# A change to a kernel

A Trainium2 kernel in Tile for eight cores. Each change is traced through the code before it is run; then its result is given, and at the end why.

## The reference

~~~python
import numpy as np
import jax
import jax.numpy as jnp
def _softmax(x, axis=-1):
    return jax.nn.softmax(x, axis=axis)
def _gelu(x):
    return jax.nn.gelu(x, approximate=True)
def _silu(x):
    return jax.nn.silu(x)
def _sigmoid(x):
    return jax.nn.sigmoid(x)
def _layernorm(x, axis=-1, eps=1e-05):
    m = jnp.mean(x, axis=axis, keepdims=True)
    v = jnp.var(x, axis=axis, keepdims=True)
    return (x - m) / jnp.sqrt(v + eps)
def _scatter_add(tgt, idx, src, axis=0):
    return tgt.at[idx].add(src)
def _segment_sum(src, seg, n):
    return jax.ops.segment_sum(src, seg, n)
kernel_name = 'mk_prb_d1_jaxref_r8_713634'
def setup_float32(seed: int=0):
    np.random.seed(seed)
    _w = jnp.asarray
    def _L0_attn_setup():
        import math
        import jax, jax.numpy as jnp
        import numpy as np
        D_MODEL = 128
        N_HEADS = 16
        HEAD_DIM = D_MODEL // N_HEADS
        def build_rope_cache(seq_len, head_dim):
            half = head_dim // 2
            inv_freq = 1.0 / 10000.0 ** (jnp.arange(half, dtype=jnp.float32) / half)
            pos = jnp.arange(seq_len, dtype=jnp.float32)
            angles = jnp.outer(pos, inv_freq)
            return (jnp.cos(angles)[None, None], jnp.sin(angles)[None, None])
        def apply_rope(x, cos, sin):
            half = x.shape[-1] // 2
            x1, x2 = (x[..., :half], x[..., half:])
            return jnp.concatenate((x1 * cos - x2 * sin, x1 * sin + x2 * cos), axis=-1)
        key = jax.random.key(0)
        ks = jax.random.split(key, 5)
        B, S = (2, 256)
        bound = 1.0 / math.sqrt(D_MODEL)
        x = jax.random.normal(ks[0], (B, S, D_MODEL), dtype=jnp.float32)
        qkv_w = jax.random.uniform(ks[1], (3 * D_MODEL, D_MODEL), minval=-bound, maxval=bound, dtype=jnp.float32)
        qkv_b = jax.random.uniform(ks[2], (3 * D_MODEL,), minval=-bound, maxval=bound, dtype=jnp.float32)
        out_w = jax.random.uniform(ks[3], (D_MODEL, D_MODEL), minval=-bound, maxval=bound, dtype=jnp.float32)
        out_b = jax.random.uniform(ks[4], (D_MODEL,), minval=-bound, maxval=bound, dtype=jnp.float32)
        return {'x': x, 'qkv_w': qkv_w, 'qkv_b': qkv_b, 'out_w': out_w, 'out_b': out_b}
    _L0_attn_in = _L0_attn_setup()
    def _L0_ffn_setup():
        import jax, jax.numpy as jnp
        import numpy as np
        TOP_K = 2
        key = jax.random.key(0)
        ks = jax.random.split(key, 6)
        B, S, D, F, E = (2, 256, 128, 512, 8)
        sd = 1.0 / np.sqrt(D)
        sf = 1.0 / np.sqrt(F)
        return {'x': jax.random.normal(ks[0], (B, S, D), jnp.float32), 'gate_w': jax.random.normal(ks[1], (D, E), jnp.float32) * sd, 'w1': jax.random.normal(ks[2], (E, D, F), jnp.float32) * sd, 'b1': jax.random.normal(ks[3], (E, F), jnp.float32) * 0.01, 'w2': jax.random.normal(ks[4], (E, F, D), jnp.float32) * sf, 'b2': jax.random.normal(ks[5], (E, D), jnp.float32) * 0.01}
    _L0_ffn_in = _L0_ffn_setup()
    _d = {'L0_attn_x': _L0_attn_in['x'], 'L0_attn_qkv_w': _L0_attn_in['qkv_w'], 'L0_attn_qkv_b': _L0_attn_in['qkv_b'], 'L0_attn_out_w': _L0_attn_in['out_w'], 'L0_attn_out_b': _L0_attn_in['out_b'], 'L0_ffn_gate_w': _L0_ffn_in['gate_w'], 'L0_ffn_w1': _L0_ffn_in['w1'], 'L0_ffn_b1': _L0_ffn_in['b1'], 'L0_ffn_w2': _L0_ffn_in['w2'], 'L0_ffn_b2': _L0_ffn_in['b2']}
    _x0 = _d['L0_attn_x']
    _d['L0_attn_x'] = jax.random.normal(jax.random.fold_in(jax.random.key(0), 1), (8, 512, 128), dtype=_x0.dtype)
    del _x0
    return _d
def reference_float32(L0_attn_x, L0_attn_qkv_w, L0_attn_qkv_b, L0_attn_out_w, L0_attn_out_b, L0_ffn_gate_w, L0_ffn_w1, L0_ffn_b1, L0_ffn_w2, L0_ffn_b2):
    def _L0_attn_ref(x, qkv_w, qkv_b, out_w, out_b):
        import math
        import jax, jax.numpy as jnp
        import numpy as np
        D_MODEL = 128
        N_HEADS = 16
        HEAD_DIM = D_MODEL // N_HEADS
        def build_rope_cache(seq_len, head_dim):
            half = head_dim // 2
            inv_freq = 1.0 / 10000.0 ** (jnp.arange(half, dtype=jnp.float32) / half)
            pos = jnp.arange(seq_len, dtype=jnp.float32)
            angles = jnp.outer(pos, inv_freq)
            return (jnp.cos(angles)[None, None], jnp.sin(angles)[None, None])
        def apply_rope(x, cos, sin):
            half = x.shape[-1] // 2
            x1, x2 = (x[..., :half], x[..., half:])
            return jnp.concatenate((x1 * cos - x2 * sin, x1 * sin + x2 * cos), axis=-1)
        B, S, D = x.shape
        H, Hd = (N_HEADS, HEAD_DIM)
        qkv = x @ qkv_w.T + qkv_b
        qkv = qkv.reshape(B, S, 3, H, Hd).transpose(2, 0, 3, 1, 4)
        q, k, v = (qkv[0], qkv[1], qkv[2])
        cos, sin = build_rope_cache(S, Hd)
        q = apply_rope(q, cos, sin)
        k = apply_rope(k, cos, sin)
        scores = jnp.einsum('bhqd,bhkd->bhqk', q, k) / math.sqrt(Hd)
        causal = jnp.triu(jnp.ones((S, S), dtype=bool), k=1)
        scores = jnp.where(causal, jnp.finfo(scores.dtype).min, scores)
        attn = jax.nn.softmax(scores, axis=-1)
        out = jnp.einsum('bhqk,bhkd->bhqd', attn, v)
        out = out.transpose(0, 2, 1, 3).reshape(B, S, D)
        return out @ out_w.T + out_b
    def _L0_ffn_ref(x, gate_w, w1, b1, w2, b2):
        import jax, jax.numpy as jnp
        import numpy as np
        TOP_K = 2
        B, S, D = x.shape
        T = B * S
        xf = x.reshape(T, D)
        gate_scores = jax.nn.softmax(xf @ gate_w, axis=-1)
        topk_scores, topk_idx = jax.lax.top_k(gate_scores, TOP_K)
        topk_scores = topk_scores / jnp.sum(topk_scores, axis=-1, keepdims=True)
        h = jax.nn.gelu(jnp.einsum('td,edf->etf', xf, w1) + b1[:, None, :], approximate=False)
        y = jnp.einsum('etf,efd->etd', h, w2) + b2[:, None, :]
        tok = jnp.arange(T)
        y_sel = y[topk_idx.T, tok[None, :]]
        out = jnp.einsum('kt,ktd->td', topk_scores.T, y_sel)
        return out.reshape(B, S, D)
    x = L0_attn_x
    xn = _layernorm(x, axis=-1)
    x = x + _L0_attn_ref(xn, L0_attn_qkv_w, L0_attn_qkv_b, L0_attn_out_w, L0_attn_out_b) + _L0_ffn_ref(xn, L0_ffn_gate_w, L0_ffn_w1, L0_ffn_b1, L0_ffn_w2, L0_ffn_b2)
    return x
_drawn_inputs = setup_float32
def setup_float32(seed=0):
    import zlib
    import numpy as np
    out = dict(_drawn_inputs(seed))
    spreads = {}
    factors = {'L0_ffn_b1': 8.0, 'L0_ffn_b2': 8.0}
    for name, (base, spread) in spreads.items():
        noise = np.random.default_rng([zlib.crc32(name.encode()), seed]).standard_normal(out[name].shape)
        drawn = base * np.exp(spread * noise) if base else spread * noise
        out[name] = jnp.asarray(drawn.astype(out[name].dtype))
    for name, factor in factors.items():
        out[name] = (out[name] * factor).astype(out[name].dtype)
    return out
def setup_inputs():
    return {k: jnp.asarray(v).astype(jnp.bfloat16) for k, v in setup_float32(0).items()}
def reference(**inputs):
    out = reference_float32(**{k: v.astype(jnp.float32) for k, v in inputs.items()})
    return jax.tree.map(lambda v: v.astype(jnp.bfloat16), out)
~~~

## The kernel

This version passes the check below.

~~~python
import numpy as np
import ml_dtypes
from contextlib import ExitStack
from concourse import bass, mybir
from concourse.libnrt import PhysicalAddress, logical_to_physical_core_id
from concourse.replica_groups import get_dma_mask_from_physical
BF = mybir.dt.bfloat16
F32 = mybir.dt.float32
U32 = mybir.dt.uint32
ACT = mybir.ActivationFunctionType
ALU = mybir.AluOpType
ENG = mybir.EngineType
S, D, H, HD = 512, 128, 16, 8
E, F = 8, 512
NT = S // 128
CAP = 56
SAFE = 64.0
BIG = 3.0e38
A_ID, A_CS, A_END = 0, 256, 768
B_TRI, B_HM, B_I8, B_IS, B_CS, B_END = 0, 128, 640, 648, 1160, 1672
def input_shard_spec():
    return {"L0_attn_x": (("core_a", "core_b", "hbm"), None, None)}
def _tables():
    half = HD // 2
    inv = (1.0 / 10000.0 ** (np.arange(half, dtype=np.float32) / half)).astype(np.float32)
    ang = np.outer(np.arange(S, dtype=np.float32), inv)
    cs = np.zeros((128, 2, S), np.float32)
    for p in range(128):
        cs[p, 0] = np.cos(ang[:, p % 4])
        cs[p, 1] = np.sin(ang[:, p % 4]) * (-1.0 if p % 8 < 4 else 1.0)
    a = np.zeros((128, A_END), np.float32)
    a[:, 0:128] = np.eye(128)
    for p in range(128):
        a[p ^ 4, 128 + p] = 1.0
    a[:, A_CS:] = cs[:, :, 0:256].reshape(128, 512)
    b = np.zeros((128, B_END), np.float32)
    k = np.arange(128)[:, None]
    q = np.arange(128)[None, :]
    b[:, B_TRI : B_TRI + 128] = k <= q
    for p in range(128):
        j = (p % 32) // 8
        b[p, B_HM + j * 128 : B_HM + (j + 1) * 128] = 1.0
    b[:, B_I8 : B_I8 + 8] = np.arange(8)
    s = np.arange(1, 65)
    b[:, B_IS : B_IS + 512] = np.repeat(np.where(s <= CAP, s, -1), 8)
    b[:, B_CS:] = cs[:, :, 256:512].reshape(128, 512)
    return a.astype(ml_dtypes.bfloat16), b.astype(ml_dtypes.bfloat16)
def _head_blocks():
    p = np.arange(128)
    return (p[:, None] // HD == p[None, :] // HD).astype(ml_dtypes.bfloat16)
def _phys(logical, node):
    return PhysicalAddress.from_phys(logical_to_physical_core_id(logical, node), node_id=node)
def _to_rank0(arm):
    dst = _phys(arm.logical - arm.logical % 8, arm.node_id_4)
    return dict(
        pid=dst.pnc,
        routing_id=dst.rid,
        dma_engine_mask=get_dma_mask_from_physical(arm.pa.phys, dst.phys),
    )
def kernel(tc, ins, outs):
    nc = tc.nc
    x_d = ins["L0_attn_x"]
    qkvw_d, qkvb_d = ins["L0_attn_qkv_w"], ins["L0_attn_qkv_b"]
    ow_d, ob_d = ins["L0_attn_out_w"], ins["L0_attn_out_b"]
    gw_d = ins["L0_ffn_gate_w"]
    w1_d, b1_d, w2_d, b2_d = ins["L0_ffn_w1"], ins["L0_ffn_b1"], ins["L0_ffn_w2"], ins["L0_ffn_b2"]
    out = outs[0]
    a_np, b_np = _tables()
    a_d = nc.inline_tensor(a_np, name="ctab_a")
    b_d = nc.inline_tensor(b_np, name="ctab_b")
    blk_d = nc.inline_tensor(_head_blocks(), name="cblk")
    z_d = nc.inline_tensor(np.zeros((1, E * F), ml_dtypes.bfloat16), name="czero")
    with ExitStack() as es:
        P = es.enter_context(tc.sbuf_pool(name="per", bufs=1))
        W = es.enter_context(tc.sbuf_pool(name="work", bufs=3))
        PS = es.enter_context(tc.psum_pool(name="ps", bufs=1))
        PM = es.enter_context(tc.psum_pool(name="pm", bufs=1))
        turn = {"n": 0, "other": 1}
        def pair_of(n):
            return n % 3 if n < 7 else (n + 1) % 3
        def psS(shape=(128, 2, 512), dt=F32, pair=None):
            if pair is None:
                pair = pair_of(turn["n"])
                turn["n"] += 1
            return PS.tile(list(shape), dt, name=f"psS{pair}", tag=f"psS{pair}")
        def psX(shape=(128, 2, 512), dt=F32):
            turn["other"] = 3 - turn["other"]
            return psS(shape, dt, pair_of(turn["n"] + turn["other"]))
        bank = {"last": 0, "held": None}
        def psM(shape, dt=F32, hold=False, same=False):
            b = 1 - (bank["last"] if bank["held"] is None else bank["held"])
            b = bank["last"] if same else b
            bank["last"] = b
            if hold:
                bank["held"] = b
            return PM.tile(shape, dt, name=f"psM{b}", tag=f"psM{b}")
        mm = nc.tensor.matmul
        V = nc.vector
        PO = nc.gpsimd
        x_sb = P.tile([128, NT, D], BF, name="x_sb")
        xr = x_d[0, :, :].rearrange("(c p) d -> p c d", p=128)
        ta = P.tile([128, A_END], BF, name="ta")
        tb = P.tile([128, B_END], BF, name="tb")
        wq_sb = P.tile([128, 2, D], BF, name="wq_sb")
        wvo_sb = P.tile([128, 2, D], BF, name="wvo_sb")
        gw_sb = P.tile([128, E], BF, name="gw_sb")
        w1_sb = P.tile([128, E, F], BF, name="w1_sb")
        w2_sb = P.tile([128, E, 4, D], BF, name="w2_sb")
        bq = P.tile([128, D], BF, name="bq")
        wl = P.tile([128, E, F], BF, name="wl")
        w1m = P.tile([128, E, F], BF, name="w1m")
        b2b = P.tile([128, 4, D], BF, name="b2b")
        b2r = P.tile([128, D], BF, name="b2r")
        ob = P.tile([128, D], BF, name="ob")
        xo = P.tile([128, 3, D], F32, name="xo")
        x3 = P.tile([64, 2, D], BF, name="x3")
        xo3 = P.tile([64, 2, D], F32, name="xo3")
        warm = P.tile([128, 512], BF, name="warm")
        blk = P.tile([128, 128], BF, name="blk")
        es.enter_context(tc.manual_schedule(engines={ENG.PE, ENG.Activation, ENG.DVE, ENG.SP, ENG.Pool}))
        nc.scalar.preload_act_table_set("natural_log_exp_and_others")
        V.memset(bq[:], 0.0)
        V.memset(warm[:], 0.0)
        nc.sync.dma_start(out=x_sb[:, 0:2, :], in_=xr[:, 0:2, :])
        nc.scalar.dma_start(out=ta[:], in_=a_d[:])
        nc.sync.dma_start(out=wq_sb[:], in_=qkvw_d[0:256, :].rearrange("(t p) d -> p t d", p=128))
        PO.dma_start(out=x_sb[:, 2:4, :], in_=xr[:, 2:4, :])
        nc.sync.dma_start(out=bq[0:6:2, :], in_=qkvb_d[:].rearrange("(t d) -> t d", t=3))
        bsrc = qkvb_d[:].rearrange("(t h f i) -> t h f i", t=3, f=2, i=4)
        bdst = bq[1:5:2, :].rearrange("p (h f i) -> p h f i", f=2, i=4)
        nc.scalar.dma_start(out=bdst[:, :, 0, :], in_=bsrc[0:2, :, 1, :])
        nc.scalar.dma_start(out=bdst[:, :, 1, :], in_=bsrc[0:2, :, 0, :])
        PO.dma_start(out=gw_sb[:], in_=gw_d[:, :])
        nc.sync.dma_start(out=tb[:], in_=b_d[:])
        nc.sync.dma_start(out=wvo_sb[:, 0, :], in_=qkvw_d[256:384, :])
        nc.sync.dma_start(out=wvo_sb[:, 1, :], in_=ow_d[:, :])
        eps = P.tile([128, 1], F32, name="eps")
        V.memset(eps[:], 1e-5)
        V.memset(b2r[:], 0.0)
        ones_mat = P.tile([128, 128], BF, name="ones_mat")
        V.memset(ones_mat[:], 1.0)
        vp = P.tile([128, NT, H, 9], BF, name="vp")
        PO.memset(vp[:], 1.0)
        PO.dma_start(out=blk[:], in_=blk_d[:])
        PO.dma_start(out=ob[:], in_=ob_d[:].unsqueeze(0).broadcast_to([128, D]))
        PO.dma_start(out=b2r[0:8, :], in_=b2_d[:, :])
        gatep = P.tile([128, NT, 8], BF, name="gatep")
        PO.dma_start(out=x3[:], in_=x_d[0, 384:512, :].rearrange("(p j) d -> p j d", j=2))
        nc.sync.dma_start(out=w1_sb[0:127, :, :], in_=w1_d[:, 0:127, :].rearrange("e d f -> d e f"))
        nc.sync.dma_start(out=w1_sb[127:128, :, :], in_=b1_d[:, :].unsqueeze(0))
        nc.sync.dma_start(out=wl[127:128, :, :].rearrange("p e f -> p (e f)"), in_=z_d[:])
        nc.sync.dma_start(out=wl[0:127, :, :], in_=w1_d[:, 127, :].unsqueeze(0).broadcast_to([127, E, F]))
        for p in range(2):
            nc.sync.dma_start(
                out=b2b[p * 64 : p * 64 + 64, :, :],
                in_=b2_d[:, :].rearrange("(e p) d -> p e d", p=2)[p : p + 1].broadcast_to([64, 4, D]),
            )
        nc.sync.dma_start(out=w2_sb[:], in_=w2_d[:, :, :].rearrange("e (c f) d -> f e c d", f=128))
        ident = ta[:, 0:128]
        idperm = ta[:, 0:256]
        csA = ta[:, A_CS:A_END].rearrange("p (s n) -> p s n", s=2)
        csB = tb[:, B_CS:B_END].rearrange("p (s n) -> p s n", s=2)
        tri = tb[:, B_TRI : B_TRI + 128]
        hmask = tb[:, B_HM : B_HM + 512].rearrange("p (j n) -> p j n", j=4)
        iota8 = tb[:, B_I8 : B_I8 + 8]
        iotas = tb[:, B_IS : B_IS + 512].rearrange("p (s e) -> p s e", e=8)
        pwarm = psM([128, 512])
        for _ in range(6):
            mm(pwarm[:], lhsT=warm[:, 0:128], rhs=warm[:], start=True, stop=True)
        st6 = P.tile([128, NT, 6], F32, name="st6")
        mv = P.tile([128, NT, 2], F32, name="mv")
        lnv = P.tile([128, NT], F32, name="lnv")
        rstd = P.tile([128, NT], F32, name="rstd")
        xn = P.tile([128, NT, D], BF, name="xn")
        xnT = P.tile([128, S], BF, name="xnT")
        xT = P.tile([128, S], BF, name="xT")
        wqk = P.tile([128, 2, 2, 128], BF, name="wqk")
        wvo = P.tile([128, 2, 128], BF, name="wvo")
        wvT, woT = wvo[:, 0, :], wvo[:, 1, :]
        def stats(c0):
            for c in (c0, c0 + 1):
                V.bn_stats(st6[:, c, :], x_sb[:, c, :])
            for c in (c0, c0 + 1):
                V.bn_aggr(mv[:, c, :], st6[:, c, :])
        def rst(c0):
            nc.scalar.activation(lnv[:, c0 : c0 + 2], mv[:, c0 : c0 + 2, 1], ACT.Ln, bias=eps[:])
            nc.scalar.activation(rstd[:, c0 : c0 + 2], lnv[:, c0 : c0 + 2], ACT.Exp, scale=-0.5)
        def norm(c0):
            for c in (c0, c0 + 1):
                V.tensor_scalar(
                    xn[:, c, :], x_sb[:, c, :], mv[:, c, 0:1], rstd[:, c : c + 1], op0=ALU.subtract, op1=ALU.mult
                )
        def trans(c0, src, dst, copy):
            px = psM([128, 2, 128], BF)
            for c in range(2):
                nc.tensor.transpose(px[:, c, :], src[:, c0 + c, :], ident)
            copy(dst[:, c0 * 128 : c0 * 128 + 256], px[:].rearrange("p c t -> p (c t)"))
        rot = P.tile([128, 2, S], BF, name="rot")
        qm = P.tile([128, 4, S], BF, name="qm")
        kT = rot[:, 1, :]
        def qk_bias(ts, pq4=None):
            if pq4 is None:
                pq4 = psS()[:].rearrange("p t (s n) -> p t s n", s=2)
            for t in ts:
                mm(
                    pq4[:, t, :, :],
                    lhsT=bq[:],
                    rhs=ident[:, 2 * t : 2 * t + 2].unsqueeze(2).broadcast_to([128, 2, 256]),
                    start=True,
                    stop=False,
                    skip_group_check=True,
                )
            return pq4
        def qk(c0, pq4):
            n0 = c0 * 128
            for t in range(2):
                for s in range(2):
                    mm(
                        pq4[:, t, s, :],
                        lhsT=wqk[:, t, s, :],
                        rhs=xnT[:, n0 : n0 + 256],
                        start=False,
                        stop=(s == 1),
                        skip_group_check=True,
                    )
            return pq4
        def rope_mul(c0, pq4, lo, n):
            c = csA if c0 == 0 else csB
            tt = W.tile([128, 2, 2, n], BF, name="tt")
            V.tensor_tensor(
                tt[:],
                pq4[:, :, :, lo : lo + n],
                c[:, :, lo : lo + n].unsqueeze(1).broadcast_to([128, 2, 2, n]),
                op=ALU.mult,
            )
            return tt
        def rope_add(c0, tt, lo, n, mid=lambda: None, eng=V):
            o = c0 * 128 + lo
            eng.tensor_tensor(rot[:, :, o : o + n], tt[:, :, 0, :], tt[:, :, 1, :], op=ALU.add)
            mid()
            eng.tensor_tensor(
                qm[:, :, o : o + n],
                rot[:, 0, o : o + n].unsqueeze(1).broadcast_to([128, 4, n]),
                hmask,
                op=ALU.mult,
            )
        def rope(c0, pq4, lo, n):
            rope_add(c0, rope_mul(c0, pq4, lo, n), lo, n)
        def vproj(c0, same=False):
            pv = psM([128, 4, 128], same=same)
            for c in range(2):
                n0 = (c0 + c) * 128
                mm(pv[:, c, :], lhsT=xnT[:, n0 : n0 + 128], rhs=wvT, start=True, stop=False)
                mm(pv[:, c, :], lhsT=ident[:, 4:5].broadcast_to([128, 128]), rhs=bq[:], start=False, stop=True)
            return pv
        def vcopy(c0, pv):
            V.tensor_copy(vp[:, c0 : c0 + 2, :, 0:8], pv[:, 0:2, :].rearrange("p c (h d) -> p c h d", d=8))
        scale = 1.0 / float(np.sqrt(HD))
        aT = P.tile([128, NT, 128], BF, name="aT")
        po_of = {}
        pend = []
        def keep_warm(o, first):
            mm(o, lhsT=warm[:, 0:128], rhs=warm[:, 0 : o.shape[-1]], start=first, stop=first, skip_group_check=True)
        def busy(n, cols=512):
            ps = psS()
            for _ in range(n):
                keep_warm(ps[:, 0, 0:cols], True)
            return ps
        def score_mm(qb, kb, gp, ps=None):
            ps = ps or psS()
            for gi in range(2):
                g = gp * 2 + gi
                mm(
                    ps[:, gi, :].rearrange("p (j q) -> p j q", j=4),
                    lhsT=kT[32 * g : 32 * g + 32, kb * 128 : (kb + 1) * 128],
                    rhs=qm[32 * g : 32 * g + 32, :, qb * 128 : (qb + 1) * 128],
                    start=True,
                    stop=True,
                )
            return ps
        def expo(qb, kb, gp, ps):
            pT = W.tile([128, 8, 128], BF, name="pT", bufs=8)
            nc.scalar.activation(pT[:], ps[:].rearrange("p g (j q) -> p (g j) q", j=4), ACT.Exp, scale=scale)
            if kb == qb:
                PO.affine_select(
                    pT[:],
                    pT[:],
                    pattern=[[0, 8], [1, 128]],
                    base=0,
                    channel_multiplier=-1,
                    compare_op=ALU.is_ge,
                    fill=0.0,
                )
            pend.append((qb, kb, gp, pT))
        def score(qb, kb, gp, ps=None):
            expo(qb, kb, gp, score_mm(qb, kb, gp, ps))
        def score2(qb, kb):
            pss = [score_mm(qb, kb, gp) for gp in range(2)]
            for gp in range(2):
                expo(qb, kb, gp, pss[gp])
        def open_po(qb, dummies=0):
            pb = psM([128, 512], hold=True)
            po_of[qb] = [pb[:, 0 : H * 9].rearrange("p (h d) -> p h d", d=9), 0, pb]
            for _ in range(dummies):
                keep_warm(pb[:], True)
        def av(n=1, dummies=0):
            for _ in range(n):
                qb, kb, gp, pT = pend.pop(0)
                if qb not in po_of:
                    open_po(qb)
                po, done, pb = po_of[qb]
                total = (qb + 1) * 2
                for hh in range(8):
                    mm(
                        po[:, gp * 8 + hh, :],
                        lhsT=pT[:, hh, :],
                        rhs=vp[:, kb, gp * 8 + hh, :],
                        start=(done == 0 and hh == 0),
                        stop=(done == total - 1 and hh == 7),
                        skip_group_check=True,
                    )
                po_of[qb][1] += 1
                for _ in range(dummies):
                    keep_warm(pb[:, 144:512], False)
        def finish(qb, mid=lambda: None):
            po = po_of[qb][0]
            bank["held"] = None
            rec = W.tile([128, H], F32, name="rec")
            V.reciprocal(rec[:], po[:, :, 8])
            mid()
            at = W.tile([128, H, 8], BF, name="at")
            V.tensor_tensor(at[:], po[:, :, 0:8], rec[:].unsqueeze(2).broadcast_to([128, H, 8]), op=ALU.mult)
            return at
        def finish_t(qb, at):
            pat = psM([128, 128], BF)
            nc.tensor.transpose(pat[:], at[:].rearrange("p h d -> p (h d)"), ident)
            V.tensor_copy(aT[:, qb, :], pat[:])
        gm = P.tile([128, 2, 128], BF, name="gm")
        chk = P.tile([1, 2], F32, name="chk")
        flag = P.tile([1, 2], mybir.dt.int32, name="flag")
        limit = SAFE / ((D + 1) * scale)
        def gram(pg):
            for t in range(2):
                mm(pg[:, t, :], lhsT=wqk[:, t, 0, :], rhs=wqk[:, t, 0, :], start=True, stop=False)
                mm(pg[:, t, :], lhsT=bq[:], rhs=bq[:], start=False, stop=True)
        def check_scores_mm(pc):
            for t in range(2):
                mm(
                    pc[:, t * H : (t + 1) * H],
                    lhsT=gm[:, t, :],
                    rhs=blk[:].rearrange("p (h d) -> p h d", d=HD)[:, :, 0],
                    start=True,
                    stop=True,
                    skip_group_check=True,
                )
        def check_cells(pc):
            V.tensor_reduce(chk[:, 0:1], pc, axis=mybir.AxisListType.X, op=ALU.max)
            yield
            V.tensor_scalar(flag[:, 0:1], chk[:, 0:1], CAP + 0.5, None, op0=ALU.is_gt)
        stats(0)
        rst(0)
        pw = psS()
        trans(0, x_sb, xT, nc.scalar.copy)
        for t in range(2):
            mm(pw[:, 0, t * 256 : (t + 1) * 256], lhsT=wq_sb[:, t, :], rhs=idperm, start=True, stop=True)
        norm(0)
        nc.scalar.copy(wqk[:].rearrange("p t s d -> p (t s d)"), pw[:, 0, :])
        pqA = qk_bias((0,))
        trans(0, xn, xnT, V.tensor_copy)
        qk_bias((1,), pqA)
        stats(2)
        qk(0, pqA)
        rst(2)
        rope(0, pqA, 0, 128)
        for t in range(2):
            mm(pw[:, 1, t * 128 : (t + 1) * 128], lhsT=wvo_sb[:, t, :], rhs=ident, start=True, stop=True)
        gram(pw[:, 1, 256:512].rearrange("p (t n) -> p t n", t=2))
        nc.scalar.copy(wvo[:].rearrange("p t d -> p (t d)"), pw[:, 1, 0:256])
        nc.scalar.activation(gm[:].rearrange("p t n -> p (t n)"), pw[:, 1, 256:512], ACT.Abs)
        trans(2, x_sb, xT, nc.scalar.copy)
        psg = psM([128, 512])
        psg8 = psg[:, 0 : (NT + 1) * 8].rearrange("p (c e) -> p c e", e=8)
        keep_warm(psg[:, 64:512], True)
        score2(0, 0)
        norm(2)
        ropeA = rope_mul(0, pqA, 128, 128)
        trans(2, xn, xnT, V.tensor_copy)
        for c in range(NT):
            mm(psg8[:, c, :], lhsT=xT[:, c * 128 : (c + 1) * 128], rhs=gw_sb[:], start=True, stop=True)
        mm(psg8[:, NT, :], lhsT=ones_mat[:], rhs=gw_sb[:], start=True, stop=True)
        lg = P.tile([128, NT, 8], F32, name="lg")
        sgw = P.tile([128, 8], F32, name="sgw")
        rope_add(0, ropeA, 128, 128, lambda: V.tensor_copy(sgw[:], psg8[:, NT, :]))
        pqB = qk_bias((0, 1))
        pvA = vproj(0, same=True)
        score2(1, 1)
        qk(2, pqB)
        V.tensor_tensor(
            lg[:],
            sgw[:].unsqueeze(1).broadcast_to([128, NT, 8]),
            mv[:, :, 0:1].broadcast_to([128, NT, 8]),
            op=ALU.mult,
        )
        vcopy(0, pvA)
        V.tensor_tensor(lg[:], psg8[:, 0:NT, :], lg[:], op=ALU.subtract)
        m8 = P.tile([128, NT, 8], F32, name="m8")
        i8 = P.tile([128, NT, 8], U32, name="i8")
        for c in range(NT):
            V.max(m8[:, c, :], lg[:, c, :])
        for c in range(NT):
            V.max_index(i8[:, c, :], m8[:, c, :], lg[:, c, :])
        ropeB0 = rope_mul(2, pqB, 0, 128)
        ropeB1 = rope_mul(2, pqB, 128, 128)
        PO.memset(xn[:, :, 127:128], 1.0)
        dd = P.tile([128, NT], F32, name="dd")
        idf = P.tile([128, NT, 2], F32, name="idf")
        eq = P.tile([128, NT, 2, 8], F32, name="eq")
        sel = P.tile([128, 2 * NT, 8], BF, name="sel")
        ed = P.tile([128, NT], F32, name="ed")
        gw12 = P.tile([128, NT, 2], F32, name="gw12")
        pos = P.tile([128, NT, 8], BF, name="pos")
        G = P.tile([128, NT, 64, 8], BF, name="G")
        Gw = P.tile([128, NT, 8, 64], BF, name="Gw")
        xgT = P.tile([128, E, NT, CAP], BF, name="xgT")
        def fold(e, eng=V):
            eng.tensor_tensor(w1m[:, e, :], w1_sb[:, e, :], wl[:, e, :], op=ALU.subtract)
        pvB = vproj(2)
        check_scores_mm(pvB[:, 2, 0:32])
        score(1, 0, 0)
        def diffs():
            V.tensor_tensor(dd[:], m8[:, :, 1], m8[:, :, 0], op=ALU.subtract)
            V.tensor_copy(idf[:], i8[:, :, 0:2])
            V.tensor_scalar(
                sel[:, NT:, :].rearrange("p c e -> p (c e)"), pvB[:, 2, 0:32], limit, 64.0, op0=ALU.is_gt, op1=ALU.mult
            )
        rope_add(2, ropeB0, 0, 128, diffs)
        open_po(0, 1)
        score(1, 0, 1, busy(1, 256))
        av(2)
        def picks():
            V.tensor_tensor(dd[:], dd[:], rstd[:], op=ALU.mult)
            V.tensor_tensor(
                eq[:],
                iota8.unsqueeze(1).unsqueeze(1).broadcast_to([128, NT, 2, 8]),
                idf[:].unsqueeze(3).broadcast_to([128, NT, 2, 8]),
                op=ALU.is_equal,
            )
        rope_add(2, ropeB1, 128, 128, eng=PO)
        score(2, 2, 0, busy(1, 256))
        picks()
        V.tensor_tensor(sel[:, 0:NT, :], eq[:, :, 0, :], eq[:, :, 1, :], op=ALU.add)
        vcopy(2, pvB)
        nc.scalar.activation(ed[:], dd[:], ACT.Exp)
        ps221 = busy(1)
        pp = psM([128, 128])
        mm(pp[:, 0:32], lhsT=tri, rhs=sel[:, 0:NT, :].rearrange("p c e -> p (c e)"), start=True, stop=True)
        mm(pp[0:1, 32:96], lhsT=ones_mat[:, 0:1], rhs=sel[:].rearrange("p c e -> p (c e)"), start=True, stop=True)
        score(2, 2, 1, ps221)
        at0 = finish(0)
        V.tensor_tensor(
            pos[:].rearrange("p c e -> p (c e)"),
            pp[:, 0:32],
            sel[:, 0:NT, :].rearrange("p c e -> p (c e)"),
            op=ALU.mult,
        )
        def onehot(c):
            V.tensor_tensor(
                G[:, c, :, :], iotas, pos[:, c, :].unsqueeze(1).broadcast_to([128, 64, 8]), op=ALU.is_equal
            )
        def weigh(eng, c):
            eng.tensor_tensor(
                Gw[:, c, :, :],
                G[:, c, :, :].rearrange("p s e -> p e s"),
                gatep[:, c, :].unsqueeze(2).broadcast_to([128, 8, 64]),
                op=ALU.mult,
            )
        pxg_of = {}
        def gather_mm(c):
            pxg = pxg_of[c] = psM([128, 64 * 8])
            mm(
                pxg[:, 0 : CAP * 8],
                lhsT=xn[:, c, :],
                rhs=G[:, c, 0:CAP, :].rearrange("p s e -> p (s e)"),
                start=True,
                stop=True,
            )
        def gather_copy(c):
            V.tensor_copy(
                xgT[:, :, c, :].rearrange("p e s -> p s e"),
                pxg_of[c][:, 0 : CAP * 8].rearrange("p (s e) -> p s e", e=8),
            )
        GT = P.tile([128, NT, 4, 128], BF, name="GT")
        ysb = P.tile([128, 4, NT, D], BF, name="ysb")
        hT = P.tile([128, E, 4 * NT * CAP + 8], BF, name="hT")
        PO.memset(hT[:, :, 4 * NT * CAP :], 0.0)
        def pairs(o, tok, rhs, start, stop):
            for j in range(2):
                mm(o[:, j, :], lhsT=tok[:, j::2], rhs=rhs, start=start, stop=stop, skip_group_check=True)
        def all_experts(x_add, pos):
            gres = P.tile([128, NT, 8], F32, name="gres")
            V.tensor_scalar(gres[:], pos[:], CAP + 0.5, None, op0=ALU.is_gt)
            V.tensor_tensor(gres[:], gres[:], gatep[:], op=ALU.mult)
            V.memset(x_add[:], 0.0)
            xa = P.tile([128, S], BF, name="xa")
            px = psX([128, NT, 128], BF)
            for c in range(NT):
                nc.tensor.transpose(px[:, c, :], xn[:, c, :], ident)
            V.tensor_copy(xa[:], px[:].rearrange("p c t -> p (c t)"))
            hs = P.tile([128, 4, S], BF, name="hs")
            w1s = P.tile([128, E, F], BF, name="w1s")
            V.tensor_tensor(w1s[:], w1_sb[:], wl[:], op=ALU.subtract)
            w1c = w1s[:].rearrange("p e (f n) -> p (e f) n", f=4)
            with tc.For_i(0, E, 1) as e:
                with tc.For_i(0, 4, 1) as f:
                    ph = psX()
                    mm(ph[:, 0, :], lhsT=w1c[:, bass.ds(e * 4 + f, 1), :], rhs=xa[:], start=True, stop=True)
                    nc.scalar.activation(hs[:, bass.ds(f, 1), :], ph[:, 0:1, :], ACT.Gelu)
                with tc.For_i(0, NT, 1) as c:
                    py = psX([128, D])
                    for f in range(4):
                        mm(
                            py[:],
                            lhsT=hs[:, f, bass.ds(c * 128, 128)],
                            rhs=w2_sb[:, bass.ds(e, 1), f, :],
                            start=(f == 0),
                            stop=False,
                        )
                    mm(
                        py[:],
                        lhsT=ident[:, bass.ds(e, 1)].broadcast_to([128, 128]),
                        rhs=b2r[:],
                        start=False,
                        stop=True,
                    )
                    yg = W.tile([128, 1, D], F32, name="yg", bufs=2)
                    V.tensor_tensor(
                        yg[:],
                        py[:].unsqueeze(1),
                        gres[:, bass.ds(c, 1), bass.ds(e, 1)].broadcast_to([128, 1, D]),
                        op=ALU.mult,
                    )
                    V.tensor_tensor(x_add[:, bass.ds(c, 1), :], x_add[:, bass.ds(c, 1), :], yg[:], op=ALU.add)
            V.tensor_tensor(xo[:], xo[:], x_add[:, 0:3, :], op=ALU.add)
            xb = P.tile([128, D], BF, name="xb")
            V.tensor_copy(xb[:], x_add[:, 3, :])
            px = psX([64, 2, D])
            pairs(px, ident, xb[:], True, True)
            V.tensor_tensor(xo3[:], xo3[:], px[:], op=ALU.add)
        def safe_attention(x_add):
            neg = P.tile([128, 128], BF, name="neg")
            V.tensor_scalar(neg[:], tri, -1.0, BIG, op0=ALU.add, op1=ALU.mult)
            cm = P.tile([128, NT, S], BF, name="cm")
            V.memset(cm[:], -BIG)
            pn = psX([128, 128], BF)
            nc.tensor.transpose(pn[:], neg[:], ident)
            for qb in range(NT):
                V.tensor_copy(cm[:, qb, qb * 128 : (qb + 1) * 128], pn[:])
                if qb:
                    V.memset(cm[:, qb, 0 : qb * 128], 0.0)
            qh = P.tile([128, S], BF, name="qh")
            asl = P.tile([128, NT, H, HD], BF, name="asl")
            hcol = blk[:].rearrange("p (h d) -> p h d", d=HD)
            with tc.For_i(0, H, 1) as h:
                V.tensor_tensor(qh[:], rot[:, 0, :], hcol[:, bass.ds(h, 1), 0].broadcast_to([128, S]), op=ALU.mult)
                with tc.For_i(0, NT, 1) as qb:
                    sc = psX()
                    mm(sc[:, 0, :], lhsT=qh[:, bass.ds(qb * 128, 128)], rhs=kT, start=True, stop=True)
                    ss = W.tile([128, 1, S], F32, name="ss", bufs=2)
                    V.tensor_tensor(ss[:], sc[:, 0:1, :], cm[:, bass.ds(qb, 1), :], op=ALU.add)
                    nm = W.tile([128, 2], F32, name="nm", bufs=2)
                    V.tensor_reduce(nm[:, 0:1], ss[:], axis=mybir.AxisListType.XY, op=ALU.max)
                    V.tensor_scalar(nm[:, 0:1], nm[:, 0:1], -scale, None, op0=ALU.mult)
                    pe = W.tile([128, NT, 128], BF, name="pe", bufs=2)
                    nc.scalar.activation(
                        pe[:].rearrange("p c n -> p (c n)"), ss[:, 0, :], ACT.Exp, scale=scale, bias=nm[:, 0:1]
                    )
                    pt = psX([128, NT, 128], BF)
                    for c in range(NT):
                        nc.tensor.transpose(pt[:, c, :], pe[:, c, :], ident)
                    pts = W.tile([128, NT, 128], BF, name="pts", bufs=2)
                    V.tensor_copy(pts[:], pt[:])
                    po = psX([128, 9])
                    for c in range(NT):
                        mm(
                            po[:],
                            lhsT=pts[:, c, :],
                            rhs=vp[:, c, bass.ds(h, 1), :],
                            start=(c == 0),
                            stop=(c == NT - 1),
                        )
                    V.reciprocal(nm[:, 1:2], po[:, 8:9])
                    V.tensor_tensor(
                        asl[:, bass.ds(qb, 1), bass.ds(h, 1), :].rearrange("p a b d -> p (a b) d"),
                        po[:, 0:8].unsqueeze(1),
                        nm[:, 1:2].unsqueeze(2).broadcast_to([128, 1, 8]),
                        op=ALU.mult,
                    )
            for qb in range(NT):
                pt = psX([128, 128], BF)
                nc.tensor.transpose(pt[:], asl[:, qb, :, :].rearrange("p h d -> p (h d)"), ident)
                V.tensor_copy(qh[:, qb * 128 : (qb + 1) * 128], pt[:])
                if qb == 3:
                    pf = psX([64, 2, D])
                    pairs(pf, qh[:, 384:512], woT, True, True)
                    V.tensor_tensor(xo3[:], pf[:], xo3[:], op=ALU.add)
                else:
                    pf = psX([128, D])
                    mm(pf[:], lhsT=qh[:, qb * 128 : (qb + 1) * 128], rhs=woT, start=True, stop=True)
                    V.tensor_tensor(xo[:, qb, :], pf[:], xo[:, qb, :], op=ALU.add)
            for at in (at0, at1):
                V.memset(at[:], 0.0)
            for _, _, _, pT in pend:
                V.memset(pT[:], 1.0)
            V.memset(vp[:, :, :, 0:8], 0.0)
            V.memset(qm[:, :, 384:512], 0.0)
        def up(e, ph=None):
            ph = ph or psS()
            phr = ph[:].rearrange("p a (f n) -> p (a f) n", f=2)[:, :, 0 : NT * CAP]
            for fc in range(4):
                mm(
                    phr[:, fc, :],
                    lhsT=w1m[:, e, fc * 128 : (fc + 1) * 128],
                    rhs=xgT[:, e, :, :].rearrange("p c s -> p (c s)"),
                    start=True,
                    stop=True,
                )
            nc.scalar.activation(
                hT[:, e, 0 : 4 * NT * CAP].rearrange("p (f n) -> p f n", f=4), phr, ACT.Gelu
            )
        def down_mm(e2, cp):
            py = psM([128, 2, D])
            for ci in range(2):
                c = cp * 2 + ci
                for fc in range(4):
                    for p in range(2):
                        lo = fc * NT * CAP + c * CAP
                        mm(
                            py[p * 64 : p * 64 + 64, ci, :],
                            lhsT=hT[:, e2 * 2 + p, lo : lo + 64],
                            rhs=w2_sb[:, e2 * 2 + p, fc, :],
                            start=(fc == 0),
                            stop=(fc == 3),
                        )
            return py
        def down_copy(e2, cp, py):
            V.tensor_tensor(
                ysb[:, e2, cp * 2 : cp * 2 + 2, :],
                py[:],
                b2b[:, e2, :].unsqueeze(1).broadcast_to([128, 2, D]),
                op=ALU.add,
            )
        def down(e2, cp):
            down_copy(e2, cp, down_mm(e2, cp))
        def scat_mm(cp):
            pgt = psM([128, 2, 4, 128], BF)
            for ci in range(2):
                c = cp * 2 + ci
                for e2 in range(4):
                    nc.tensor.transpose(
                        pgt[:, ci, e2, :], Gw[:, c, 2 * e2 : 2 * e2 + 2, :].rearrange("p e s -> p (e s)"), ident
                    )
            return pgt
        def scat_copy(cp, pgt):
            V.tensor_copy(GT[:, cp * 2 : cp * 2 + 2, :, :], pgt[:])
        def scat(cp):
            scat_copy(cp, scat_mm(cp))
        score(2, 0, 0, busy(1))
        av(2)
        onehot(0)
        cells = check_cells(pp[0:1, 32:96])
        next(cells)
        gather_mm(0)
        score(2, 0, 1)
        onehot(1)
        for _ in cells:
            pass
        V.tensor_scalar(dd[:], ed[:], 1.0, None, op0=ALU.add)
        onehot(2)
        gather_copy(0)
        score(2, 1, 0)
        ps211 = busy(1)
        gather_mm(1)
        V.reciprocal(gw12[:, :, 0], dd[:])
        V.tensor_tensor(gw12[:, :, 1], gw12[:, :, 0], ed[:], op=ALU.mult)
        onehot(3)
        av(2)
        gather_copy(1)
        keep_warm(ps211[:, 0, :], True)
        score(2, 1, 1, ps211)
        gather_mm(2)
        at1 = finish(1)
        gather_copy(2)
        gather_mm(3)
        gather_copy(3)
        fold(0, PO)
        fold(1, PO)
        PO.tensor_tensor(eq[:], eq[:], gw12[:].unsqueeze(3).broadcast_to([128, NT, 2, 8]), op=ALU.mult)
        PO.tensor_tensor(gatep[:], eq[:, :, 0, :], eq[:, :, 1, :], op=ALU.add)
        PO.tensor_tensor(xo[:], x_sb[:, 0:3, :], ob[:].unsqueeze(1).broadcast_to([128, 3, D]), op=ALU.add)
        PO.tensor_tensor(xo3[:], x3[:], ob[0:64, :].unsqueeze(1).broadcast_to([64, 2, D]), op=ALU.add)
        need = nc.values_load(
            flag[0:1, 0:1], min_val=0, max_val=1, skip_runtime_bounds_check_because="written as a comparison result"
        )
        with tc.If(need > 0):
            x_add = P.tile([128, NT, D], F32, name="x_add")
            pc = psX([128, 32])
            mm(
                pc[0:1, :],
                lhsT=ones_mat[:, 0:1],
                rhs=sel[:, NT:, :].rearrange("p c e -> p (c e)"),
                start=True,
                stop=True,
            )
            V.tensor_reduce(chk[:, 1:2], pc[0:1, :], axis=mybir.AxisListType.X, op=ALU.max)
            V.tensor_scalar(flag[:, 1:2], chk[:, 1:2], 0.5, None, op0=ALU.is_gt)
            unsafe = nc.values_load(
                flag[0:1, 1:2], min_val=0, max_val=1, skip_runtime_bounds_check_because="written as a comparison result"
            )
            all_experts(x_add, pos)
            with tc.If(unsafe > 0):
                safe_attention(x_add)
        for c in range(NT):
            weigh(PO, c)
        up(0)
        fold(2)
        up(1)
        fold(3)
        av(2)
        finish_t(0, at0)
        up(2)
        fold(4)
        finish_t(1, at1)
        av(2)
        up(3)
        fold(5)
        fold(6)
        fold(7)
        av(2)
        at2 = finish(2)
        up(4)
        up(5)
        down(0, 0)
        up(6)
        scat(0)
        up(7)
        finish_t(2, at2)
        down(0, 1)
        score2(3, 3)
        down(1, 0)
        down(1, 1)
        down(2, 0)
        down(2, 1)
        score2(3, 0)
        down(3, 0)
        down(3, 1)
        scat(1)
        score2(3, 1)
        res = P.tile([128, 3, D], BF, name="res")
        res3 = P.tile([64, 2, D], BF, name="res3")
        acc3 = P.tile([64, 2, D], F32, name="acc3")
        def combine(c):
            pf = psM([128, D])
            mm(pf[:], lhsT=aT[:, c, :], rhs=woT, start=True, stop=False)
            for e2 in range(4):
                mm(pf[:], lhsT=GT[:, c, e2, :], rhs=ysb[:, e2, c, :], start=False, stop=(e2 == 3))
            V.tensor_tensor(res[:, c, :], pf[:], xo[:, c, :], op=ALU.add)
        def combine3():
            pf = psM([64, 2, D])
            for j in range(2):
                for e2 in range(4):
                    mm(pf[:, j, :], lhsT=GT[:, 3, e2, j::2], rhs=ysb[:, e2, 3, :], start=(e2 == 0), stop=(e2 == 3))
            V.tensor_tensor(acc3[:], pf[:], xo3[:], op=ALU.add)
        combine(0)
        combine(1)
        av(2)
        score2(3, 2)
        combine(2)
        av(2)
        combine3()
        av(2)
        av(2)
        at3 = finish(3)
        finish_t(3, at3)
        pf = psM([64, 2, D])
        pairs(pf, aT[:, 3, :], woT, True, True)
        V.tensor_tensor(res3[:], pf[:], acc3[:], op=ALU.add)
        gath = P.tile([128, 8, 3, D], BF, name="gath")
        gath3 = P.tile([64, 8, 2 * D], BF, name="gath3")
        res3f = res3[:].rearrange("p j d -> p (j d)")
        od = out[:, 0:384, :].rearrange("b (c p) d -> p b c d", p=128)
        od3 = out[:, 384:512, :].rearrange("b (p j) d -> p b (j d)", j=2)
        with tc.collective(replica_groups=[list(range(8))], shared_outs=[gath[:], gath3[:]], sems=NT) as cc:
            for arm in tc.SwitchCoreId([ENG.Pool, ENG.SP], n=128):
                r = arm.logical % 8
                if r != 0:
                    for qb in range(3):
                        cc.remote_dma(gath[:, r, qb, :], res[:, qb, :], remote_sem=cc.sems[qb], **_to_rank0(arm))
                    cc.remote_dma(gath3[:, r, :], res3f, remote_sem=cc.sems[3], **_to_rank0(arm))
                else:
                    cc.wait_entry_barrier(synchronizes=[])
                    n = 0
                    for s in range(1, 8):
                        sp = _phys(arm.logical + s, arm.node_id_4)
                        n += bin(get_dma_mask_from_physical(sp.phys, arm.pa.phys)).count("1")
                    for qb in range(3):
                        nc.sync.dma_start(out=od[:, 0, qb, :], in_=res[:, qb, :])
                        cc.wait_inc(cc.sems[qb], n, acquire=[gath[:, 1:8, qb, :]])
                        nc.sync.dma_start(out=od[:, 1:8, qb, :], in_=gath[:, 1:8, qb, :])
                    nc.sync.dma_start(out=od3[:, 0, :], in_=res3f)
                    cc.wait_inc(cc.sems[3], n, acquire=[gath3[:, 1:8, :]])
                    nc.sync.dma_start(out=od3[:, 1:8, :], in_=gath3[:, 1:8, :])
~~~

## The check

Each version is built for the chip and then run in the instruction-level simulator with its race detector on. The run must end, and the outputs must be finite and agree with the reference within bounds. A version can fail by a data race, a semaphore race, a deadlock, NaN or inf, wrong values, a read of memory that it has not written, or a refusal by the build. The simulator fills memory that was never written with NaN and refuses most reads of bytes that still belong to an earlier tile. Tile gives a tile its slot at its first write; tiles of one tag take their slots in the order in which the code first writes them, while other ready work may be reordered; a deadlock over slots is found when the kernel is built.

## Change 1, to the kernel above

~~~diff
--- before.py
+++ after.py
@@ -113,8 +113,6 @@
         b2r = P.tile([128, D], BF, name="b2r")
         ob = P.tile([128, D], BF, name="ob")
         xo = P.tile([128, 3, D], F32, name="xo")
-        x3 = P.tile([64, 2, D], BF, name="x3")
-        xo3 = P.tile([64, 2, D], F32, name="xo3")
         warm = P.tile([128, 512], BF, name="warm")
         blk = P.tile([128, 128], BF, name="blk")
         es.enter_context(tc.manual_schedule(engines={ENG.PE, ENG.Activation, ENG.DVE, ENG.SP, ENG.Pool}))
@@ -145,7 +143,6 @@
         PO.dma_start(out=ob[:], in_=ob_d[:].unsqueeze(0).broadcast_to([128, D]))
         PO.dma_start(out=b2r[0:8, :], in_=b2_d[:, :])
         gatep = P.tile([128, NT, 8], BF, name="gatep")
-        PO.dma_start(out=x3[:], in_=x_d[0, 384:512, :].rearrange("(p j) d -> p j d", j=2))
         nc.sync.dma_start(out=w1_sb[0:127, :, :], in_=w1_d[:, 0:127, :].rearrange("e d f -> d e f"))
         nc.sync.dma_start(out=w1_sb[127:128, :, :], in_=b1_d[:, :].unsqueeze(0))
         nc.sync.dma_start(out=wl[127:128, :, :].rearrange("p e f -> p (e f)"), in_=z_d[:])
@@ -331,8 +328,8 @@
             at = W.tile([128, H, 8], BF, name="at")
             V.tensor_tensor(at[:], po[:, :, 0:8], rec[:].unsqueeze(2).broadcast_to([128, H, 8]), op=ALU.mult)
             return at
-        def finish_t(qb, at):
-            pat = psM([128, 128], BF)
+        def finish_t(qb, at, pat=None):
+            pat = pat or psM([128, 128], BF)
             nc.tensor.transpose(pat[:], at[:].rearrange("p h d -> p (h d)"), ident)
             V.tensor_copy(aT[:, qb, :], pat[:])
         gm = P.tile([128, 2, 128], BF, name="gm")
@@ -495,7 +492,9 @@
         PO.memset(hT[:, :, 4 * NT * CAP :], 0.0)
         def pairs(o, tok, rhs, start, stop):
             for j in range(2):
-                mm(o[:, j, :], lhsT=tok[:, j::2], rhs=rhs, start=start, stop=stop, skip_group_check=True)
+                mm(
+                    o[:, j, :], lhsT=tok[:, j::2], rhs=rhs, start=start and j == 0, stop=stop, skip_group_check=True
+                )
         def all_experts(x_add, pos):
             gres = P.tile([128, NT, 8], F32, name="gres")
             V.tensor_scalar(gres[:], pos[:], CAP + 0.5, None, op0=ALU.is_gt)
@@ -541,11 +540,7 @@
                     )
                     V.tensor_tensor(x_add[:, bass.ds(c, 1), :], x_add[:, bass.ds(c, 1), :], yg[:], op=ALU.add)
             V.tensor_tensor(xo[:], xo[:], x_add[:, 0:3, :], op=ALU.add)
-            xb = P.tile([128, D], BF, name="xb")
-            V.tensor_copy(xb[:], x_add[:, 3, :])
-            px = psX([64, 2, D])
-            pairs(px, ident, xb[:], True, True)
-            V.tensor_tensor(xo3[:], xo3[:], px[:], op=ALU.add)
+            V.tensor_tensor(x_sb[:, 3, :], x_sb[:, 3, :], x_add[:, 3, :], op=ALU.add)
         def safe_attention(x_add):
             neg = P.tile([128, 128], BF, name="neg")
             V.tensor_scalar(neg[:], tri, -1.0, BIG, op0=ALU.add, op1=ALU.mult)
@@ -599,14 +594,10 @@
                 pt = psX([128, 128], BF)
                 nc.tensor.transpose(pt[:], asl[:, qb, :, :].rearrange("p h d -> p (h d)"), ident)
                 V.tensor_copy(qh[:, qb * 128 : (qb + 1) * 128], pt[:])
-                if qb == 3:
-                    pf = psX([64, 2, D])
-                    pairs(pf, qh[:, 384:512], woT, True, True)
-                    V.tensor_tensor(xo3[:], pf[:], xo3[:], op=ALU.add)
-                else:
-                    pf = psX([128, D])
-                    mm(pf[:], lhsT=qh[:, qb * 128 : (qb + 1) * 128], rhs=woT, start=True, stop=True)
-                    V.tensor_tensor(xo[:, qb, :], pf[:], xo[:, qb, :], op=ALU.add)
+                pf = psX([128, D])
+                mm(pf[:], lhsT=qh[:, qb * 128 : (qb + 1) * 128], rhs=woT, start=True, stop=True)
+                dst = x_sb[:, 3, :] if qb == 3 else xo[:, qb, :]
+                V.tensor_tensor(dst, pf[:], dst, op=ALU.add)
             for at in (at0, at1):
                 V.memset(at[:], 0.0)
             for _, _, _, pT in pend:
@@ -697,7 +688,6 @@
         PO.tensor_tensor(eq[:], eq[:], gw12[:].unsqueeze(3).broadcast_to([128, NT, 2, 8]), op=ALU.mult)
         PO.tensor_tensor(gatep[:], eq[:, :, 0, :], eq[:, :, 1, :], op=ALU.add)
         PO.tensor_tensor(xo[:], x_sb[:, 0:3, :], ob[:].unsqueeze(1).broadcast_to([128, 3, D]), op=ALU.add)
-        PO.tensor_tensor(xo3[:], x3[:], ob[0:64, :].unsqueeze(1).broadcast_to([64, 2, D]), op=ALU.add)
         need = nc.values_load(
             flag[0:1, 0:1], min_val=0, max_val=1, skip_runtime_bounds_check_because="written as a comparison result"
         )
@@ -739,11 +729,11 @@
         at2 = finish(2)
         up(4)
         up(5)
+        finish_t(2, at2)
         down(0, 0)
         up(6)
         scat(0)
         up(7)
-        finish_t(2, at2)
         down(0, 1)
         score2(3, 3)
         down(1, 0)
@@ -753,11 +743,10 @@
         score2(3, 0)
         down(3, 0)
         down(3, 1)
+        score2(3, 1)
         scat(1)
-        score2(3, 1)
         res = P.tile([128, 3, D], BF, name="res")
         res3 = P.tile([64, 2, D], BF, name="res3")
-        acc3 = P.tile([64, 2, D], F32, name="acc3")
         def combine(c):
             pf = psM([128, D])
             mm(pf[:], lhsT=aT[:, c, :], rhs=woT, start=True, stop=False)
@@ -766,24 +755,33 @@
             V.tensor_tensor(res[:, c, :], pf[:], xo[:, c, :], op=ALU.add)
         def combine3():
             pf = psM([64, 2, D])
+            pairs(pf, ident, x_sb[:, 3, :], True, False)
             for j in range(2):
-                for e2 in range(4):
-                    mm(pf[:, j, :], lhsT=GT[:, 3, e2, j::2], rhs=ysb[:, e2, 3, :], start=(e2 == 0), stop=(e2 == 3))
-            V.tensor_tensor(acc3[:], pf[:], xo3[:], op=ALU.add)
+                mm(
+                    pf[:, j, :],
+                    lhsT=ident[:, 0:1].broadcast_to([128, 64]),
+                    rhs=ob[:],
+                    start=False,
+                    stop=False,
+                    skip_group_check=True,
+                )
+            for e2 in range(4):
+                pairs(pf, GT[:, 3, e2, :], ysb[:, e2, 3, :], False, False)
+            return pf
         combine(0)
         combine(1)
         av(2)
         score2(3, 2)
         combine(2)
         av(2)
-        combine3()
+        pf3 = combine3()
         av(2)
         av(2)
         at3 = finish(3)
-        finish_t(3, at3)
-        pf = psM([64, 2, D])
-        pairs(pf, aT[:, 3, :], woT, True, True)
-        V.tensor_tensor(res3[:], pf[:], acc3[:], op=ALU.add)
+        finish_t(3, at3, psS([128, 128], BF))
+        pairs(pf3, aT[:, 3, :], woT, False, True)
+        nc.scalar.copy(res3[:, 0, :], pf3[:, 0, :])
+        V.tensor_copy(res3[:, 1, :], pf3[:, 1, :])
         gath = P.tile([128, 8, 3, D], BF, name="gath")
         gath3 = P.tile([64, 8, 2 * D], BF, name="gath3")
         res3f = res3[:].rearrange("p j d -> p (j d)")
~~~

### Trace

1. The hunks in order.
 - Tiles `x3` and `xo3` go (SBUF pool `per`).
 - The Pool DMA into `x3` goes.
 - `finish_t` takes an optional `pat`.
 - `pairs` sets `start` only at `j == 0`.
 - `all_experts` adds `x_add[:, 3, :]` into `x_sb[:, 3, :]`; one `psX` call goes.
 - `safe_attention` uses one `psX([128, D])` form, with `x_sb[:, 3, :]` as the target at `qb == 3`.
 - The Pool add into `xo3` goes.
 - `finish_t(2, at2)` moves ahead of `down(0, 0)` (tags psM0/psM1).
 - `score2(3, 1)` moves ahead of `scat(1)`.
 - `acc3` goes; `combine3` accumulates x, the bias and the experts in one psM tile and returns it.
 - The tail puts the `at3` transpose in a psS tile, adds the projection into `pf3`, and evacuates it by ScalarE and VectorE halves.

2. Removed names. `x3` was read only by the Pool add, which is gone. `xo3` was read in `all_experts`, `safe_attention` and `combine3`; all three are rewritten. `acc3` was read only by the old last add. No dangling name remains, and SBUF use falls.

3. Does the residual reach the right rows? `x_sb[:, 3, :]` holds token 384+p on partition p, since `xr` is `(c p) d -> p c d`, and its bytes come from the Pool DMA `x_sb[:, 2:4, :]`. `pairs(pf, ident, x_sb[:, 3, :], True, False)` uses `ident[:, j::2]`, shape [128, 64], so output row m at j is x row 2m+j: row 0 gives tokens 384 and 385, row 31 gives 446 and 447, row 63 gives 510 and 511. `od3` uses `(p j)`, the same pairing. The bias matmul has `ident[:, 0:1]` broadcast to [128, 64]: only k=0 is 1, so each row gets `ob[0, :]`, and `ob` holds the vector on every partition by DMA. Both operands are bf16 in SBUF with fp32 PSUM output. The values match the old sum.

4. Does `start=start and j == 0` leave j=1 adding to old data? `pf` is [64, 2, 128] fp32, 1024 bytes a partition, inside one bank. The first matmul has start=True on 64 partitions, quadrants 0 and 1. The Trainium skill's PSUM page says that `first_mm` clears the bits over the whole 2 KiB bank in the quadrants written. So j=1 finds columns 128–255 clear and overwrites, provided the j=0 matmul is earlier; the same page has PSUM writes from the PE land in issue order. Afterwards the two bias matmuls, eight expert matmuls (e2 = 0..3, j = 0,1) and two projection matmuls all have start=False and add. Each j therefore gets 1+1+4+1 = 7 terms, and no second start cuts a sum off.

5. Can another tile take `pf3`'s bank while it stays open over two `av(2)` calls? Pending blocks before the first late `av(2)` are (3,3), (3,0), (3,1), two each. That call opens po 3 with hold=True in bank h. `combine(2)` then takes 1−h, and `combine3` takes 1−h again, after `combine(2)`'s VectorE add has read it. The remaining `av` calls write the po in h. `finish(3)` clears held and calls no psM; `finish_t(3, at3, psS([128, 128], BF))` supplies its own tile, and `pat or psM(...)` does not evaluate psM when pat is an object, the same form as `ps = ps or psS()` in `score_mm`. No psM request follows. The old form would have taken one here; the psS argument is what avoids it.

6. The psS tile in the tail. `score2(3, 2)` takes two successive pairs; the next pair is the third in rotation, last used by the second tile of `score2(3, 1)`. Its exp precedes in ScalarE order and waits for nothing after it. The 256-byte bf16 transpose fits that slot. No cycle over slots arises.

7. `finish_t(2, at2)` earlier. During po 2, the two `finish_t` calls use the other bank, so last is 1−h and the next psM request is h, po 2's bank. That bank frees after the VectorE multiply making `at2`, which the transpose needs anyway. VectorE then copies to `aT[:, 2, :]` before `down_copy`. The alternation continues with each tile consumed in VectorE order. For these psM banks PE waits only on earlier VectorE work.

8. `score2(3, 1)` before `scat(1)`. The psS order is unchanged. pT has bufs=8: at most six blocks are pending, then two are consumed before (3,2) is made. `scat(1)` still precedes every `combine`, so GT is written before use. Closed.

9. Fallback branch. The write to `x_sb[:, 3, :]` is VectorE, with bf16 and fp32 SBUF inputs or one PSUM input, which is legal. `xa` comes from `xn`, and `xo` was made before the branch, so after the branch only `combine3` reads the changed chunk. The extra bf16 rounding is about that of the output. One fewer psX flips its parity for `safe_attention`; sc, pt and po still alternate over two pairs, each consumed before its next writer, and no earlier psS tile is unread there.

10. Do `nc.scalar.copy(res3[:, 0, :], pf3[:, 0, :])` and `V.tensor_copy(res3[:, 1, :], pf3[:, 1, :])` collide? Both read one bank in the same quadrants, and nothing in program text separates them. The PSUM page of the Trainium skill says read against read on ScalarE and VectorE raises the error even at disjoint columns. However, Tile's bank tracker serializes any same-bank pair of two engines within one tensor, and both reads are of tile `pf3`; `manual_schedule` fixes order, with the kernel still relying on Tile for every semaphore. The pair runs in turn. Their writes are disjoint halves of `res3`, both before the remote DMA or the output DMA reads `res3f`.

11. Are those last reads after the projection? Both read `pf3` written by `pairs(pf3, aT[:, 3, :], woT, False, True)`, tracked on the same tile, and `aT[:, 3, :]` is written by the VectorE copy in `finish_t`. The output is finite, and rounded once to bf16.

12. Weighing. No certain fault appears. The riskiest access is the two-engine read of `pf3`'s bank, closed by Tile's ordering of same-bank pairs within a tensor; next is the single start in `pairs`, closed by the whole-bank clear. The forecast is a pass.

Verdict before the run: it passes the check (chance of passing: 85 in 100).

### Result

The version passed the check.

## Why change 1 passed

A near version gave wrong values:

~~~text
AssertionError: relative error 3.178432e-01 > 2e-2
assert 0.31784316952365843 < 0.02
~~~

From that version to this one:

~~~diff
--- before.py
+++ after.py
@@ -493,5 +493,7 @@
         def pairs(o, tok, rhs, start, stop):
             for j in range(2):
-                mm(o[:, j, :], lhsT=tok[:, j::2], rhs=rhs, start=start, stop=stop, skip_group_check=True)
+                mm(
+                    o[:, j, :], lhsT=tok[:, j::2], rhs=rhs, start=start and j == 0, stop=stop, skip_group_check=True
+                )
         def all_experts(x_add, pos):
             gres = P.tile([128, NT, 8], F32, name="gres")
~~~

The place that could most easily break is the one bank in which `combine3` holds two open sums. `pf` is [64, 2, 128] fp32, 1024 bytes a partition, so j=0 and j=1 share one 2 KiB bank and quadrants 0 and 1. The PSUM page of the Trainium skill gives the deciding rule: `first_mm` clears the written-bits, not the data, over the whole bank in those quadrants. A later matmul without it overwrites where the bit is clear.

`start=start and j == 0` clears once. The j=1 residual then overwrites, and every later bias, expert and projection matmul adds.

In the near version, `start=start` made the j=1 residual matmul clear the j=0 bits. The bias matmul for j=0, with `start=False`, then replaced the residual. Tokens 384, 386, ..., 510 lost x: 64 of each core's 512. The message gives only the error, 0.318 against 0.02, so which tokens lost x is read from the code; that line is the only difference. If all tokens weigh alike, losing x in one eighth of them gives about 0.354 times the ratio of x's norm to the output's, which is compatible.

The earlier kernel used the same `pairs` safely: each call there had both `start` and `stop` true and added nothing afterwards. Its `combine3` finished j=0 before j=1 started.

The trace in hindsight. The forecast was right. Step 4 decided it: it named the whole-bank clear, the PE's issue order and the 7 terms for each j (1+1+4+1), which is exactly the line that the near version lacks. Recounted, the 8 expert matmuls, the tokens 446 and 447 of row 31, the six pending blocks and the pair reused in step 6 all agree with the code. 

The run settles the row pairing, the bank choice for `pf3` and the slot order in the simulator. Step 10's two-engine read passed there too; on a chip it is not run, and rests on Tile ordering same-bank pairs within a tensor. Nothing printed shows that the inputs take the fallback branch of step 9.

To carry over. When separately finished sums in one PSUM bank and quadrant become interleaved open sums, check that only the first matmul issued there carries `start=True`, and that later sums begin on cleared columns.
